# A change to a kernel

A Trainium2 kernel in raw Bass. Each change is traced through the code before it is run; then its result is given, and at the end why.

## The inputs

From the reference program:

~~~python
kernel_name = 'mk_prb_d1_jaxref_r8_b47a8b'
~~~

The reference program's inputs, by name, type and shape:

~~~text
L0_attn_query: float32 [2, 512, 256]
L0_attn_w_q: float32 [256, 2048]
L0_attn_b_q: float32 [2048]
L0_attn_w_k: float32 [256, 2048]
L0_attn_b_k: float32 [2048]
L0_attn_w_v: float32 [256, 2048]
L0_attn_b_v: float32 [2048]
L0_attn_w_o: float32 [2048, 256]
L0_attn_b_o: float32 [256]
L0_ffn_gate_w: float32 [60, 256]
L0_ffn_shared_gate_w: float32 [1, 256]
L0_ffn_w13: float32 [60, 352, 256]
L0_ffn_w2: float32 [60, 256, 176]
L0_ffn_se_gate_up_w: float32 [1408, 256]
L0_ffn_se_down_w: float32 [256, 704]
~~~

## The kernel

This version passes the check below. Parts that the changes do not touch are left out, as marked.

~~~python
from contextlib import ExitStack
# ... lines 2 to 7 stand in the diff
ALU = mybir.AluOpType
ACT = mybir.ActivationFunctionType
AX = mybir.AxisListType
P = 128
BATCH, SEQ, D = 2, 512, 256
TOK = BATCH * SEQ
TT = TOK // P
QT = SEQ // P
HC = D // P
NH, HD = 16, 128
UNITS = BATCH * NH
E, TOPK, I = 60, 4, 176
IH = I // 2
SHARED = 4
SCALE = float(HD) ** -0.5
MASKED = -1e10
# ... lines 24 to 33 stand in the diff
    with ExitStack() as ctx:
        def sb(name, shape, dt=F32):
            return ctx.enter_context(nc.sbuf_tensor(name, shape, dt))
        def sem(name):
            return ctx.enter_context(nc.semaphore(name))
        x_slots = nc.dram_tensor("x_slots", [TILES * P, D], F32)
        y_slots = nc.dram_tensor("y_slots", [TILES * P, D], F32)
        banks = [ctx.enter_context(nc.psum_tensor(f"bank{k}", [P, 512], F32)) for k in range(8)]
# ... lines 42 to 111 stand in the diff
        y_st = [sem(f"y_st{k}") for k in range(RING)]
# ... lines 113 to 122 stand in the diff
            sem("rt_" + n) for n in ("shift", "exp", "chosen", "ntile", "owner"))
        count_ps, start_ps, owner_ps = sem("count_ps"), sem("start_ps"), sem("owner_ps")
        slots_rdy, owners_rdy, sgate_rdy = sem("slots_rdy"), sem("owners_rdy"), sem("sgate_rdy")
        s_h, s_sil, s_hid, s_hTp, s_hT, s_y, s_acc = (
            sem("s_" + n) for n in ("h", "sil", "hid", "hTp", "hT", "y", "acc"))
# ... lines 128 to 137 stand in the diff
        def _(sp):
# ... lines 139 to 147 stand in the diff
                if due(i - RING + 1):
                    sp.wait_ge(e_xTp, i - RING + 1)
                if due(i - RING + 1):
                    sp.wait_ge(e_h, i - RING + 1)
                if due(i - RING + 1):
                    sp.wait_ge(e_y, i - RING + 1)
                e = sp.value_load(owners[0:1, bass.ds(i, 1)], min_val=0, max_val=E - 1)
                sp.dma_start(x_t[:, k, :], x_slots[bass.ds(i * P, P), :]).then_inc(ld_tile[k], 16)
                sp.dma_start(wup[:, k, :], w_up[bass.ds(e, 1)].rearrange("s p n -> p (s n)")).then_inc(ld_tile[k], 16)
                sp.dma_start(wdn[:, k, :], w_down[bass.ds(e, 1)].rearrange("s p n -> p (s n)")).then_inc(ld_tile[k], 16)
            for i in range(RING):
                load_tile(i, i)
            with sp.Fori(1, TILES // RING) as n:
                for k in range(RING):
                    load_tile(n * RING + k, k)
            for i in range(TILES // RING * RING, TILES):
# ... lines 164 to 182 stand in the diff
            for t in range(TT):
                sp.wait_ge(total, t + 1)
                sp.dma_start(out[t * P:(t + 1) * P, :], acc[:, t, :]).then_inc(out_st, 16)
            sp.wait_ge(out_st, 16 * TT)
        def combine(pool, n):
            t, j = divmod(n, TOPK)
            weight = top[:, t, j:j + 1]
            sums_before = (TOPK - 1) * t + max(j - 1, 0)
            pool.wait_ge(fetched[n % 4], 16 * (n // 4 + 1))
            if due(sums_before):
                pool.wait_ge(summed, sums_before)
            into = moe[:, t, :] if j == 0 else part[:, :]
            pool.tensor_scalar(into, got[:, n % 4, :], weight, None, ALU.mult).then_inc(scaled, 1)
            if j:
                pool.wait_ge(scaled, n + 1)
                pool.tensor_tensor(moe[:, t, :], moe[:, t, :], part[:, :], ALU.add).then_inc(summed, 1)
        @block.gpsimd
        def _(pool):
            pool.memset(zeros[:, :], 0.0).then_inc(const0, 1)
            pool.memset(ident[:, :], 0.0).then_inc(const1, 1)
            pool.memset(identb[:, :], 0.0).then_inc(const1, 1)
            pool.memset(maskb[:, :], 0.0).then_inc(const1, 1)
            pool.memset(earlier[:, :], 1.0).then_inc(const1, 1)
            pool.memset(upto[:, :], 1.0).then_inc(const1, 1)
            pool.memset(onesb[:, :], 1.0).then_inc(const1, 1)
            pool.wait_ge(const1, 6)
            for m in (ident, identb):
                pool.affine_select(out=m[:, :], in_=m[:, :], compare_op=ALU.not_equal, fill=1.0,
                                   base=0, pattern=[[-1, P]], channel_multiplier=1).then_inc(const2, 1)
            pool.affine_select(out=maskb[:, :], in_=maskb[:, :], compare_op=ALU.is_ge, fill=MASKED / SCALE,
                               base=0, pattern=[[-1, P]], channel_multiplier=1).then_inc(const2, 1)
            pool.affine_select(out=earlier[:, :], in_=earlier[:, :], compare_op=ALU.is_ge, fill=0.0,
                               base=-1, pattern=[[1, P]], channel_multiplier=-1).then_inc(const2, 1)
            pool.affine_select(out=upto[:, :], in_=upto[:, :], compare_op=ALU.is_ge, fill=0.0,
# ... lines 217 to 244 stand in the diff
            for n in range(2 * HC):
                c, g = n % HC, n // HC
                for m in range(4):
                    t = 4 * g + m
                    pe.wait_ge(xn_rdy, t + 1)
                    ins = pe.transpose(banks[n][:, m * P:(m + 1) * P], xn[:, t, c * P:(c + 1) * P], ident[:, :])
                ins.then_inc(xnT_ps, 1)
            pe.wait_ge(xnT_rdy, 4)
            pe.wait_ge(ld_gates, 16)
            for t in range(TT):
                for c in range(HC):
# ... lines 256 to 261 stand in the diff
                    pe.matmul(banks[5][:, t * E:(t + 1) * E], (earlier if s == t else onesb)[:, :],
                              chosen[:, s, :], start=s == 0, stop=s == t)
# ... lines 264 to 269 stand in the diff
            pe.wait_ge(rt_owner, 1)
            pe.matmul(banks[6][0:1, 0:P], ownerb[:, :], identb[:, :], start=True, stop=True).then_inc(owner_ps, 1)
            pe.wait_ge(ld_shared, 32)
            last = SHARED * TT - 1
            def s_step(k, q, t):
# ... lines 275 to 308 left out
            pe.wait_ge(s_acc, last + 1)
            def e_step(i, j):
# ... lines 311 to 330 left out
                if not static or 0 <= i + 2 < TILES:
                    k, b = (j + 2) % RING, j % 2
                    if static:
                        pe.wait_ge(ld_tile[k], 48 * ((i + 2) // RING + 1))
                    else:
                        pe.wait_ge(ld_tile[k], 48 * (1 + (j + 2) // RING) + (i - j) * (48 // RING))
# ... lines 337 to 341 left out
                if not static or 0 <= i - 1 < TILES:
# ... lines 343 to 345 left out
                    if due(i - 2):
                        pe.wait_ge(e_yc, i - 2)
                    for c in range(2):
                        ins = pe.matmul(banks[6 + b][:, 0:D], hT[:, b, c * P:(c + 1) * P],
                                        wdn[:, k, c * D:(c + 1) * D], start=c == 0, stop=c == 1)
# ... lines 351 to 405 stand in the diff
                                               prob[:, P_AT[q] + k * P:P_AT[q] + (k + 1) * P], ident[:, :])
                            at += P
                    ins.then_inc(a_tp, 1)
# ... lines 409 to 415 stand in the diff
                    elif h == 0:
                        pe.wait_ge(a_vs, u + 3 + g)
                    else:
# ... lines 419 to 437 stand in the diff
                    project(u + 1, (j + 1) % 4, n + (j == 3))
                if exists(u, UNITS):
                    transposes(u)
                if exists(u - 1, UNITS):
                    output(u - 1, (j - 1) % 4, n - (j == 0))
                if exists(u + 1, UNITS):
                    scores(u + 1)
                if exists(u, UNITS):
                    weigh(u, j)
            run_units(pe, a_step)
        @block.scalar
# ... lines 449 to 463 stand in the diff
            act.activation(sgate[:, :], logits[:, :, E:E + 1].rearrange("p t a -> p (t a)"), ACT.Exp,
                           scale=-1.0).then_inc(sg_exp, 1)
            def s_step(k, t):
                if exists(k + 1, SHARED * TT):
                    b = (t + 1) % 2
# ... lines 469 to 471 left out
                    act.activation(sil[:, b, :], banks[b][:, 0:I], ACT.Silu).then_inc(s_sil, 1)
                if exists(k, SHARED * TT):
# ... lines 474 to 477 left out
                    act.activation(hT[:, b, :], banks[2 + b][0:IH, 0:2 * P], ACT.Copy).then_inc(s_hT, 1)
            run_shared(act, lambda k, q, t: s_step(k, t))
            def e_step(i, j):
                if exists(i + 1, TILES):
# ... lines 482 to 485 left out
                    act.activation(sil[:, b, :], banks[b][:, 0:I], ACT.Silu).then_inc(e_sil, 1)
                if exists(i, TILES):
# ... lines 488 to 491 left out
                    act.activation(hT[:, b, :], banks[2 + b][0:IH, 0:2 * P], ACT.Copy).then_inc(e_hT, 1)
                if exists(i - 2, TILES):
                    k = (j - 2) % RING
                    if due(i - 1):
                        act.wait_ge(e_yc, i - 1)
                    act.dma_start(y_slots[bass.ds((i - 2) * P, P), :], y_sb[:, k, :]).then_inc(y_st[k], 16)
# ... lines 498 to 532 stand in the diff
            chain = [0]
            def link(ins):
                chain[0] += 1
                ins.then_inc(dve_chain, 1)
                dve.wait_ge(dve_chain, chain[0])
# ... lines 538 to 544 left out
            dve.tensor_scalar(vareps[:, :], mv[:, :, 1], EPS, None, ALU.add).then_inc(var_rdy, 1)
            dve.wait_ge(root_rdy, 1)
            link(dve.reciprocal(rstd[:, :], root[:, :]))
            link(dve.tensor_tensor(root[:, :], rstd[:, :], rstd[:, :], ALU.mult))
            link(dve.tensor_tensor(root[:, :], root[:, :], vareps[:, :], ALU.mult))
            link(dve.tensor_scalar(root[:, :], root[:, :], -0.5, 1.5, ALU.mult, ALU.add))
            link(dve.tensor_tensor(rstd[:, :], rstd[:, :], root[:, :], ALU.mult))
            for t in range(TT):
# ... lines 553 to 560 stand in the diff
            dve.wait_ge(const2, 7)
            link(dve.tensor_reduce(lmax[:, :], logits, AX.X, ALU.max))
            dve.tensor_tensor(shifted[:, :, :], logits, lmax[:, :, None].to_broadcast(over), ALU.subtract).then_inc(rt_shift, 1)
            dve.wait_ge(rt_exp, 1)
            link(dve.tensor_reduce(psum_e[:, :], probs[:, :, :], AX.X, ALU.add))
# ... lines 566 to 574 left out
            for j in range(TOPK):
                ins = dve.tensor_tensor(onehot[:, j], iota_e[:, None, :].to_broadcast(over),
                                        topf[:, :, j:j + 1].to_broadcast(over), ALU.is_equal)
            link(ins)
            for j in range(2):
# ... lines 580 to 585 stand in the diff
            dve.tensor_scalar(ntileb[:, :], ntile[:, :], ROUND, None, ALU.subtract).then_inc(rt_ntile, 1)
            dve.wait_ge(start_ps, 1)
            link(dve.tensor_scalar(ends[:, :], banks[7][:, 64:64 + E], iota_p[:, 0:1], None, ALU.is_le))
            link(dve.tensor_reduce(owner[:, :], ends[:, :], AX.X, ALU.add))
            dve.tensor_scalar(ownerb[:, :], owner[:, :], float(E - 1), None, ALU.min).then_inc(rt_owner, 1)
# ... lines 591 to 596 left out
            dve.tensor_copy(slot[:, :, :], slotf[:, :, :]).then_inc(slots_rdy, 1)
            dve.wait_ge(owner_ps, 1)
            dve.tensor_copy(owners[:, :], banks[6][0:1, 0:P]).then_inc(owners_rdy, 1)
            dve.wait_ge(sg_exp, 1)
            link(dve.tensor_scalar(sgate[:, :], sgate[:, :], 1.0, None, ALU.add))
            dve.reciprocal(sgate[:, :], sgate[:, :]).then_inc(sgate_rdy, 1)
            dve.wait_ge(sgate_rdy, 1)
            dve.wait_ge(acc_init, 1)
            def s_step(k, t):
                if exists(k + 1, SHARED * TT):
# ... lines 607 to 610 left out
                    dve.tensor_tensor(hid[:, b, :], sil[:, b, :], banks[b][:, I:2 * I], ALU.mult).then_inc(s_hid, 1)
                if exists(k - 1, SHARED * TT):
# ... lines 613 to 617 left out
                    dve.scalar_tensor_tensor(out=acc[:, t0, :], in0=banks[6 + b][:, 0:D], scalar=sgate[:, t0:t0 + 1],
                                             in1=acc[:, t0, :], op0=ALU.mult, op1=ALU.add).then_inc(s_acc, 1)
            run_shared(dve, lambda k, q, t: s_step(k, t))
            def e_step(i, j):
                if exists(i + 1, TILES):
# ... lines 623 to 626 left out
                    dve.tensor_tensor(hid[:, b, :], sil[:, b, :], banks[b][:, I:2 * I], ALU.mult).then_inc(e_hid, 1)
                if exists(i + 2, TILES):
# ... lines 629 to 632 left out
                    dve.tensor_copy(xT[:, b, :], banks[4 + b][:, 0:HC * P]).then_inc(e_xT, 1)
                if exists(i - 1, TILES):
                    b, k = (j - 1) % 2, (j - 1) % RING
                    if due(i):
                        dve.wait_ge(e_y, i)
                    if isinstance(i, int):
                        if due(16 * ((i - 1) // RING)):
                            dve.wait_ge(y_st[k], 16 * ((i - 1) // RING))
                    else:
# ... lines 642 to 678 stand in the diff
                        for m in range(2):
                            q = 2 * g + m
                            to = acc[:, (j0 // 2) * QT + q, :]
                            ins = dve.scalar_tensor_tensor(out=to, in0=banks[6 + g][:, m * D:(m + 1) * D],
                                                           scalar=rsum[:, j0 % 2, q:q + 1], in1=to,
                                                           op0=ALU.mult, op1=ALU.add)
# ... lines 685 to 696 stand in the diff
            for t in range(TT):
                dve.tensor_tensor(acc[:, t, :], acc[:, t, :], moe[:, t, :], ALU.add).then_inc(total, 1)
def exists(index, count):
    return not isinstance(index, int) or 0 <= index < count
# ... lines 701 to 727 left out
def kernel(L0_attn_query, L0_attn_w_q, L0_attn_b_q, L0_attn_w_k, L0_attn_b_k, L0_attn_w_v, L0_attn_b_v,
# ... lines 729 to 738 left out
    w_qk = f(np.concatenate([by_head(L0_attn_w_q).reshape(NH, P, HC * HD), by_head(L0_attn_w_k).reshape(NH, P, HC * HD),
                             column(L0_attn_b_q), column(L0_attn_b_k)], axis=2))
    w_v = f(np.asarray(L0_attn_w_v).reshape(HC, P, NH // 2, 2 * HD).transpose(2, 1, 0, 3).reshape(NH // 2, P, HC * 2 * HD))
    w_o = f(np.asarray(L0_attn_w_o).reshape(NH, HD, D))
    gate_up = np.asarray(L0_ffn_se_gate_up_w).reshape(2, SHARED, I, D).transpose(1, 0, 2, 3).reshape(SHARED, 2 * I, D)
    down = np.asarray(L0_ffn_se_down_w).reshape(D, SHARED, I).transpose(1, 0, 2)
    up_all = np.concatenate([np.asarray(L0_ffn_w13), gate_up])
    down_all = np.concatenate([np.asarray(L0_ffn_w2), down])
    w_up = f(up_all.transpose(0, 2, 1).reshape(E + SHARED, HC, P, 2 * I).transpose(0, 2, 1, 3).reshape(E + SHARED, P, HC * 2 * I))
    w_down = f(down_all.transpose(0, 2, 1).reshape(E + SHARED, 2, IH, D).transpose(0, 2, 1, 3).reshape(E + SHARED, IH, 2 * D))
# ... lines 749 to 755 stand in the diff
    args = [nc.dram_tensor(name, a.shape, mybir.dt.from_np(a.dtype), kind="ExternalInput").ap() for name, a in arrays.items()]
    out = nc.dram_tensor("out", (TOK, D), F32, kind="ExternalOutput").ap()
    layer_kernel(nc, *args, out)
    r = run_bass_kernel_spmd(nc, [arrays], core_ids=[0])
    return r.results[0]["out"].reshape(BATCH, SEQ, D)
~~~

## The check

Each version is built for the chip and then run in the instruction-level simulator with its race detector on. The run must end, and the outputs must be finite and agree with the reference within bounds. A version can fail by a data race, a semaphore race, a deadlock, NaN or inf, wrong values, a read of memory that it has not written, or a refusal by the build. The simulator fills memory that was never written with NaN and refuses most reads of bytes that still belong to an earlier tile.

## Change 1, to the kernel above

~~~diff
--- before.py
+++ after.py
@@ -2,6 +2,7 @@
 import concourse.bass as bass
 from concourse import mybir
 F32 = mybir.dt.float32
+F32R = mybir.dt.float32r
 BF16 = mybir.dt.bfloat16
 I32 = mybir.dt.int32
 U32 = mybir.dt.uint32
@@ -24,10 +25,17 @@
 EPS = 1e-5
 TILES = (TOK * TOPK + E * (P - 1)) // P
 RING = 8
+ZERO_PARTS = 16
 ROUND = 1.5 * 2 ** 23
-P_AT = {0: 0, 2: 128, 1: 512, 3: 768}
-PT_AT = {0: 0, 1: 512, 3: 896, 2: 1024}
-PCOLS = 1280
+P_AT = (0, P, 3 * P, 6 * P)
+PCOLS = 10 * P
+PT_AT = {0: 0, 3: 4 * P, 1: 6 * P, 2: 9 * P}
+PT_COLS = 11 * P
+PT_FROM = (0, P, 2 * P, 2 * P)
+SCORES = ((0, 0, 0, 2 * P), (1, 0, 2 * P, 2 * P), (2, 1, 0, 3 * P), (3, 2, 0, 4 * P))
+TRANSPOSED = ((3, 0, PT_AT[0], 4 * P), (4, 0, PT_AT[3] + P, 4 * P), (1, 0, PT_AT[2], 2 * P))
+PASSES = ((1, 0), (0, 1), (0, 0))
+HI, LO = 0, 1
 def due(count):
     return not isinstance(count, int) or count > 0
 def layer_kernel(nc, x, w_qk, w_v, w_o, b_v, b_o, gates, w_up, w_down, out):
@@ -42,70 +50,83 @@
         ident = sb("ident", [P, P])
         identb = sb("identb", [P, P], BF16)
         maskb = sb("maskb", [P, P], BF16)
-        earlier = sb("earlier", [P, P], BF16)
-        upto = sb("upto", [P, P], BF16)
-        onesb = sb("onesb", [P, P], BF16)
-        iota_e = sb("iota_e", [P, E])
-        iota_p = sb("iota_p", [P, 1])
-        zeros = sb("zeros", [P, TILES * D // 8])
-        x_sb = sb("x_sb", [P, TT, D])
-        xn = sb("xn", [P, TT, D])
-        xnT = sb("xnT", [P, HC, TOK])
         acc = sb("acc", [P, TT, D])
         moe = sb("moe", [P, TT, D])
-        bo_sb = sb("bo_sb", [P, D])
-        bv_sb = sb("bv_sb", [P, NH * HD])
-        stats = sb("stats", [P, TT, 6])
-        mv = sb("mv", [P, TT, 2])
-        rstd = sb("rstd", [P, TT])
-        vareps = sb("vareps", [P, TT])
-        root = sb("root", [P, TT])
-        gates_sb = sb("gates_sb", [P, HC, E + 1])
-        lmax = sb("lmax", [P, TT])
-        shifted = sb("shifted", [P, TT, E])
-        probs = sb("probs", [P, TT, E])
-        psum_e = sb("psum_e", [P, TT])
+        xnT_r = sb("xnT_r", [P, 2, HC, TOK], F32R)
         top = sb("top", [P, TT, 8])
-        topi = sb("topi", [P, TT, 8], U32)
-        topf = sb("topf", [P, TT, 8])
-        onehot = sb("onehot", [P, TOPK, TT, E])
-        pair = sb("pair", [P, 2, TT, E])
-        chosen = sb("chosen", [P, TT, E], BF16)
-        ntile = sb("ntile", [E, P])
-        ntileb = sb("ntileb", [E, P], BF16)
-        ends = sb("ends", [P, E])
-        base = sb("base", [P, E])
-        place = sb("place", [P, TT, E])
-        slotf = sb("slotf", [P, TOPK, TT])
         slot = sb("slot", [P, TOPK, TT], I32)
-        owner = sb("owner", [P, 1])
-        ownerb = sb("ownerb", [P, 1], BF16)
-        owners = sb("owners", [1, P], I32)
-        sgate = sb("sgate", [P, TT])
-        wup_sh = sb("wup_sh", [P, SHARED, HC * 2 * I])
-        wdn_sh = sb("wdn_sh", [IH, SHARED, 2 * D])
-        x_t = sb("x_t", [P, RING, D])
-        wup = sb("wup", [P, RING, HC * 2 * I])
-        wdn = sb("wdn", [IH, RING, 2 * D])
-        xT = sb("xT", [P, 2, HC * P])
-        sil = sb("sil", [P, 2, I])
-        hid = sb("hid", [P, 2, I])
-        hT = sb("hT", [IH, 2, 2 * P])
         y_sb = sb("y_sb", [P, RING, D])
         got = sb("got", [P, 4, D])
         part = sb("part", [P, D])
-        wqk_sb = sb("wqk_sb", [P, 2, 2 * HC * HD + 2])
-        wv_sb = sb("wv_sb", [P, HC * 2 * HD])
-        wo_sb = sb("wo_sb", [P, 2, D])
-        qT = sb("qT", [P, SEQ])
-        kT = sb("kT", [P, SEQ])
-        v_sb = sb("v_sb", [P, 2, QT, 2 * HD])
-        prob = sb("prob", [P, PCOLS])
-        probT = sb("probT", [P, PCOLS])
-        oT = sb("oT", [P, SEQ])
+        wqk_in = sb("wqk_in", [P, 2, 2 * HC * HD + 2])
+        wv_in = sb("wv_in", [P, HC * 2 * HD])
+        wo_in = sb("wo_in", [P, 2, D])
+        bias_qk = sb("bias_qk", [P, 2, 2])
+        wqk_r = sb("wqk_r", [P, 2, 2, 2 * HC * HD], F32R)
+        wv_r = sb("wv_r", [P, 2, HC * 2 * HD], F32R)
+        wo_r = sb("wo_r", [P, 2, 2, D], F32R)
         nmax = sb("nmax", [P, 2, QT])
+        nmaxs = sb("nmaxs", [P, 2, QT])
         sums = sb("sums", [P, 2, QT])
         rsum = sb("rsum", [P, 2, QT])
+        early = ExitStack()
+        def sb1(name, shape, dt=F32):
+            return early.enter_context(nc.sbuf_tensor(name, shape, dt))
+        earlier = sb1("earlier", [P, P], BF16)
+        upto = sb1("upto", [P, P], BF16)
+        onesb = sb1("onesb", [P, P], BF16)
+        iota_e = sb1("iota_e", [P, E])
+        iota_p = sb1("iota_p", [P, 1])
+        zeros = sb1("zeros", [P, TILES * D // ZERO_PARTS])
+        x_sb = sb1("x_sb", [P, TT, D])
+        xn = sb1("xn", [P, TT, D])
+        xnT = sb1("xnT", [P, HC, TOK])
+        bo_sb = sb1("bo_sb", [P, D])
+        bvT = sb1("bvT", [P, NH])
+        stats = sb1("stats", [P, TT, 6])
+        mv = sb1("mv", [P, TT, 2])
+        rstd = sb1("rstd", [P, TT])
+        vareps = sb1("vareps", [P, TT])
+        root = sb1("root", [P, TT])
+        gates_sb = sb1("gates_sb", [P, HC, E + 1])
+        lmax = sb1("lmax", [P, TT])
+        shifted = sb1("shifted", [P, TT, E])
+        probs = sb1("probs", [P, TT, E])
+        psum_e = sb1("psum_e", [P, TT])
+        topi = sb1("topi", [P, TT, 8], U32)
+        topf = sb1("topf", [P, TT, 8])
+        onehot = sb1("onehot", [P, TOPK, TT, E])
+        pair = sb1("pair", [P, 2, TT, E])
+        chosen = sb1("chosen", [P, TT, E], BF16)
+        ntile = sb1("ntile", [E, P])
+        ntileb = sb1("ntileb", [E, P], BF16)
+        ends = sb1("ends", [P, E])
+        base = sb1("base", [P, E])
+        place = sb1("place", [P, TT, E])
+        slotf = sb1("slotf", [P, TOPK, TT])
+        owner = sb1("owner", [P, 1])
+        ownerb = sb1("ownerb", [P, 1], BF16)
+        owners = sb1("owners", [1, P], I32)
+        sgate = sb1("sgate", [P, TT])
+        wup_sh = sb1("wup_sh", [P, SHARED, HC * 2 * I])
+        wdn_sh = sb1("wdn_sh", [IH, SHARED, 2 * D])
+        x_t = sb1("x_t", [P, RING, D])
+        wup = sb1("wup", [P, RING, HC * 2 * I])
+        wdn = sb1("wdn", [IH, RING, 2 * D])
+        xT = sb1("xT", [P, 2, HC * P])
+        sil = sb1("sil", [P, 2, I])
+        hid = sb1("hid", [P, 2, I])
+        hT = sb1("hT", [IH, 2, 2 * P])
+        wo_all = wup[:, :, :].rearrange("p k n -> p (k n)")[:, 0:NH * D]
+        early.close()
+        qT_r = sb("qT_r", [P, 2, SEQ], F32R)
+        kT_r = sb("kT_r", [P, 2, SEQ], F32R)
+        v_r = sb("v_r", [P, 2, 2, QT, 2 * HD], F32R)
+        prob = sb("prob", [P, PCOLS])
+        probT_r = sb("probT_r", [P, 2, PT_COLS], F32R)
+        oT_r = sb("oT_r", [P, 2, SEQ], F32R)
+        def value(ap):
+            return ap.bitcast(F32)
         ld_x, ld_gates, ld_bias, ld_shared = sem("ld_x"), sem("ld_gates"), sem("ld_bias"), sem("ld_shared")
         zeroed, scattered, out_st = sem("zeroed"), sem("scattered"), sem("out_st")
         ld_tile = [sem(f"ld_tile{k}") for k in range(RING)]
@@ -113,10 +134,14 @@
         fetched = [sem(f"fetched{k}") for k in range(4)]
         ld_qk = [sem(f"ld_qk{k}") for k in range(2)]
         ld_o = [sem(f"ld_o{k}") for k in range(2)]
-        ld_v = sem("ld_v")
+        ld_v, ld_wo_all = sem("ld_v"), sem("ld_wo_all")
+        split_qk = [sem(f"split_qk{k}") for k in range(2)]
+        split_o = [sem(f"split_o{k}") for k in range(2)]
+        split_v, split_hi, bias_cp = sem("split_v"), sem("split_hi"), sem("bias_cp")
         const0, const1, const2 = sem("const0"), sem("const1"), sem("const2")
         dve_chain, xn_rdy = sem("dve_chain"), sem("xn_rdy")
         var_rdy, root_rdy = sem("var_rdy"), sem("root_rdy")
+        bias_ps, xnT_hi, xnT_lo = sem("bias_ps"), sem("xnT_hi"), sem("xnT_lo")
         xnT_ps, xnT_rdy, acc_init = sem("xnT_ps"), sem("xnT_rdy"), sem("acc_init")
         gate_ps, sg_exp = sem("gate_ps"), sem("sg_exp")
         rt_shift, rt_exp, rt_chosen, rt_ntile, rt_owner = (
@@ -128,10 +153,11 @@
         e_xTp, e_xT, e_h, e_sil, e_hid, e_hTp, e_hT, e_y, e_yc = (
             sem("e_" + n) for n in ("xTp", "xT", "h", "sil", "hid", "hTp", "hT", "y", "yc"))
         scaled, summed = sem("scaled"), sem("summed")
-        a_q, a_k, a_v, a_qs, a_ks, a_vs = (sem("a_" + n) for n in ("q", "k", "v", "qs", "ks", "vs"))
-        a_s, a_max, a_exp, a_tp, a_pt, a_ptd, a_pv, a_ot = (
-            sem("a_" + n) for n in ("s", "max", "exp", "tp", "pt", "ptd", "pv", "ot"))
-        a_rs, a_out, a_acc = sem("a_rs"), sem("a_out"), sem("a_acc")
+        a_q, a_k, a_v, a_qh, a_kh, a_vh, a_qs, a_ks, a_vs = (
+            sem("a_" + n) for n in ("q", "k", "v", "qh", "kh", "vh", "qs", "ks", "vs"))
+        a_s, a_mx, a_max, a_exp, a_tp, a_pth, a_pt, a_pv, a_oth, a_ot = (
+            sem("a_" + n) for n in ("s", "mx", "max", "exp", "tp", "pth", "pt", "pv", "oth", "ot"))
+        a_rs, a_out, a_acc, pad_rdy = sem("a_rs"), sem("a_out"), sem("a_acc"), sem("pad_rdy")
         total = sem("total")
         block = ctx.enter_context(nc.Block())
         @block.sync
@@ -139,9 +165,11 @@
             sp.dma_start(x_sb[:, :, :], x.rearrange("(t p) d -> p t d", p=P)).then_inc(ld_x, 16)
             sp.dma_start(gates_sb[:, :, :], gates).then_inc(ld_gates, 16)
             sp.dma_start(bo_sb[:, :], b_o.to_broadcast([P, D])).then_inc(ld_bias, 16)
-            sp.dma_start(bv_sb[:, :], b_v.to_broadcast([P, NH * HD])).then_inc(ld_bias, 16)
+            sp.dma_start(bvT[:, :], b_v).then_inc(ld_bias, 16)
+            sp.dma_start(wo_all.rearrange("p (h n) -> p h n", n=D), w_o.rearrange("h p n -> p h n")).then_inc(ld_wo_all, 16)
             sp.dma_start(wup_sh[:, :, :], w_up[E:E + SHARED].rearrange("s p n -> p s n")).then_inc(ld_shared, 16)
             sp.dma_start(wdn_sh[:, :, :], w_down[E:E + SHARED].rearrange("s p n -> p s n")).then_inc(ld_shared, 16)
+            sp.wait_ge(bias_ps, 1)
             sp.wait_ge(owners_rdy, 1)
             sp.wait_ge(scattered, 16 * TOPK * TT)
             def load_tile(i, k):
@@ -164,19 +192,16 @@
                 load_tile(i, i % RING)
             def load_pair(n):
                 for h in range(2):
-                    if due(4 * n - 1 + h):
-                        sp.wait_ge(a_qs, 4 * n - 1 + h)
-                    if due(4 * n - 1 + h):
-                        sp.wait_ge(a_ks, 4 * n - 1 + h)
-                    sp.dma_start(wqk_sb[:, h, :], w_qk[bass.ds(2 * n + h, 1)].rearrange("s p n -> p (s n)")).then_inc(ld_qk[h], 16)
-                    if h == 0:
-                        if due(4 * n):
-                            sp.wait_ge(a_v, 4 * n)
-                        sp.dma_start(wv_sb[:, :], w_v[bass.ds(n, 1)].rearrange("s p n -> p (s n)")).then_inc(ld_v, 16)
+                    if due(n):
+                        sp.wait_ge(split_qk[h], n)
+                    sp.dma_start(wqk_in[:, h, :], w_qk[bass.ds(2 * n + h, 1)].rearrange("s p n -> p (s n)")).then_inc(ld_qk[h], 16)
+                if due(n):
+                    sp.wait_ge(split_v, n)
+                sp.dma_start(wv_in[:, :], w_v[bass.ds(n, 1)].rearrange("s p n -> p (s n)")).then_inc(ld_v, 16)
                 for h in range(2):
-                    if due(2 * (4 * n - 1 + h)):
-                        sp.wait_ge(a_out, 2 * (4 * n - 1 + h))
-                    sp.dma_start(wo_sb[:, h, :], w_o[bass.ds(2 * n + h, 1)].rearrange("s p n -> p (s n)")).then_inc(ld_o[h], 16)
+                    if due(n):
+                        sp.wait_ge(split_o[h], n)
+                    sp.dma_start(wo_in[:, h, :], w_o[bass.ds(2 * n + h, 1)].rearrange("s p n -> p (s n)")).then_inc(ld_o[h], 16)
             load_pair(0)
             with sp.Fori(1, NH // 2) as n:
                 load_pair(n)
@@ -217,28 +242,47 @@
                                base=0, pattern=[[1, P]], channel_multiplier=-1).then_inc(const2, 1)
             pool.iota(iota_e[:, :], pattern=[[1, E]], base=0, channel_multiplier=0, allow_small_or_imprecise_dtypes=True).then_inc(const2, 1)
             pool.iota(iota_p[:, :], pattern=[[1, 1]], base=0, channel_multiplier=1, allow_small_or_imprecise_dtypes=True).then_inc(const2, 1)
-            pool.wait_ge(zeroed, 16 * 8)
+            pool.wait_ge(zeroed, 16 * ZERO_PARTS)
             pool.wait_ge(slots_rdy, 1)
             for t in range(TT):
                 for j in range(TOPK):
                     pool.indirect_dma_start(
                         out=x_slots[:, :], out_offset=bass.IndirectOffsetOnAxis(ap=slot[:, j, t:t + 1], axis=0),
                         in_=xn[:, t, :], in_offset=None).then_inc(scattered, 16)
-            for k in range(RING):
-                pool.wait_ge(y_st[k], 16 * ((TILES - 1 - k) // RING + 1))
-            n = 0
-            for t in range(TT):
+            def split(source, hi, lo, n, done):
+                pool.tensor_copy(hi, source).then_inc(split_hi, 1)
+                pool.wait_ge(split_hi, n + 1)
+                pool.tensor_tensor(lo, source, value(hi), ALU.subtract).then_inc(done, 1)
+            for n in range(NH // 2):
+                for h in range(2):
+                    pool.wait_ge(ld_qk[h], 16 * n + 16)
+                    if due(n):
+                        pool.wait_ge(a_k, 4 * n - 1 + h)
+                        pool.wait_ge(a_qs, 4 * n - 1 + h)
+                        pool.wait_ge(a_ks, 4 * n - 1 + h)
+                    pool.tensor_copy(bias_qk[:, h, :], wqk_in[:, h, 4 * HD:4 * HD + 2]).then_inc(bias_cp, 1)
+                    split(wqk_in[:, h, 0:4 * HD], wqk_r[:, h, HI, :], wqk_r[:, h, LO, :], 5 * n + h, split_qk[h])
+                    if h == 0:
+                        pool.wait_ge(ld_v, 16 * n + 16)
+                        if due(n):
+                            pool.wait_ge(a_v, 4 * n)
+                        split(wv_in[:, :], wv_r[:, HI, :], wv_r[:, LO, :], 5 * n + 2, split_v)
+                for h in range(2):
+                    pool.wait_ge(ld_o[h], 16 * n + 16)
+                    if due(n):
+                        pool.wait_ge(a_out, 2 * (4 * n - 1 + h))
+                    split(wo_in[:, h, :], wo_r[:, h, HI, :], wo_r[:, h, LO, :], 5 * n + 3 + h, split_o[h])
+                if n == 0:
+                    for k in range(RING):
+                        pool.wait_ge(y_st[k], 16 * ((TILES - 1 - k) // RING + 1))
                 for j in range(TOPK):
-                    if due(n - 3):
-                        pool.wait_ge(scaled, n - 3)
+                    if due(n):
+                        pool.wait_ge(scaled, TOPK * (n - 1) + j + 1)
                     pool.indirect_dma_start(
-                        out=got[:, n % 4, :], out_offset=None, in_=y_slots[:, :],
-                        in_offset=bass.IndirectOffsetOnAxis(ap=slot[:, j, t:t + 1], axis=0)).then_inc(fetched[n % 4], 16)
-                    if n >= 2:
-                        combine(pool, n - 2)
-                    n += 1
-            for m in (n - 2, n - 1):
-                combine(pool, m)
+                        out=got[:, j, :], out_offset=None, in_=y_slots[:, :],
+                        in_offset=bass.IndirectOffsetOnAxis(ap=slot[:, j, n:n + 1], axis=0)).then_inc(fetched[j], 16)
+                for j in range(TOPK):
+                    combine(pool, TOPK * n + j)
         @block.tensor
         def _(pe):
             pe.wait_ge(const2, 7)
@@ -256,6 +300,12 @@
                     ins = pe.matmul(banks[4][:, t * 64:t * 64 + E + 1], xnT[:, c, t * P:(t + 1) * P],
                                     gates_sb[:, c, :], start=c == 0, stop=c == HC - 1)
             ins.then_inc(gate_ps, 1)
+            pe.wait_ge(ld_wo_all, 16)
+            pe.wait_ge(ld_bias, 32)
+            for h in range(NH):
+                ins = pe.matmul(banks[7][:, 256:512], bvT[:, h:h + 1].to_broadcast([P, P]),
+                                wo_all[:, h * D:(h + 1) * D], start=h == 0, stop=h == NH - 1)
+            ins.then_inc(bias_ps, 1)
             pe.wait_ge(rt_chosen, 1)
             for t in range(TT):
                 for s in range(t + 1):
@@ -264,6 +314,7 @@
             for t in range(TT):
                 ins = pe.matmul(banks[6][0:E, 0:P], chosen[:, t, :], onesb[:, :], start=t == 0, stop=t == TT - 1)
             ins.then_inc(count_ps, 1)
+            pe.wait_ge(acc_init, 1)
             pe.wait_ge(rt_ntile, 1)
             pe.matmul(banks[7][:, 0:E], ntileb[:, :], earlier[0:E, 0:E], start=True, stop=True)
             pe.matmul(banks[7][:, 64:64 + E], ntileb[:, :], upto[0:E, 0:E], start=True, stop=True).then_inc(start_ps, 1)
@@ -351,55 +402,55 @@
                     ins.then_inc(e_y, 1)
             run_tiles(pe, e_step)
             pe.wait_ge(e_yc, TILES)
+            def three(out_, stationary, moving, first=True, last=True):
+                for m, (a, b) in enumerate(PASSES):
+                    ins = pe.matmul(out_, stationary(a), moving(b), start=first and m == 0, stop=last and m == 2)
+                return ins
             def project(u, j, n):
                 h, b = j % 2, j // 2
-                pe.wait_ge(ld_qk[h], 16 * n + 16)
+                pe.wait_ge(split_qk[h], n + 1)
                 for which, done in ((0, a_q), (1, a_k)):
                     if isinstance(u, int) and u == 1:
                         pe.wait_ge(a_vs, 1 + which)
                     elif isinstance(u, int) and u == 2:
                         pe.wait_ge((a_qs, a_ks)[which], 2)
-                    else:
-                        if due(2 * (u - 3) + 1 + which):
-                            pe.wait_ge(a_acc, 2 * (u - 3) + 1 + which)
+                    elif due(u):
+                        pe.wait_ge(a_acc, 2 * (u - 3) + 1 + which)
                     for c in range(HC):
                         at = (which * HC + c) * HD
-                        ins = pe.matmul(banks[6 + which][:, :], wqk_sb[:, h, at:at + HD],
-                                        xnT[:, c, b * SEQ:(b + 1) * SEQ], start=c == 0, stop=c == HC - 1)
+                        ins = three(banks[6 + which][:, :], lambda a: wqk_r[:, h, a, at:at + HD],
+                                    lambda a: xnT_r[:, a, c, b * SEQ:(b + 1) * SEQ], c == 0, c == HC - 1)
                     ins.then_inc(done, 1)
                 if h == 0:
-                    pe.wait_ge(ld_v, 16 * n + 16)
+                    pe.wait_ge(split_v, n + 1)
                     for g in range(2):
                         pe.wait_ge((a_qs, a_ks)[g], u + 1)
                         for m in range(2):
                             t = b * QT + 2 * g + m
                             for c in range(HC):
-                                ins = pe.matmul(banks[6 + g][:, m * 2 * HD:(m + 1) * 2 * HD],
-                                                xnT[:, c, t * P:(t + 1) * P],
-                                                wv_sb[:, c * 2 * HD:(c + 1) * 2 * HD], start=c == 0, stop=c == HC - 1)
+                                ins = three(banks[6 + g][:, m * 2 * HD:(m + 1) * 2 * HD],
+                                            lambda a: xnT_r[:, a, c, t * P:(t + 1) * P],
+                                            lambda a: wv_r[:, a, c * 2 * HD:(c + 1) * 2 * HD], c == 0, c == HC - 1)
                         ins.then_inc(a_v, 1)
             def scores(u):
                 pe.wait_ge(a_qs, u + 1)
                 pe.wait_ge(a_ks, u + 1)
-                if due(3 * u):
+                if due(u):
                     pe.wait_ge(a_exp, 3 * u)
-                if due(2 * u):
-                    pe.wait_ge(a_pt, 2 * u)
-                for q, bank, at in ((0, 0, 0), (2, 0, P), (1, 1, 0), (3, 2, 0)):
-                    keys = (q + 1) * P
-                    pe.matmul(banks[bank][:, at:at + keys], qT[:, q * P:(q + 1) * P], kT[:, 0:keys],
-                              start=True, stop=False)
-                    ins = pe.matmul(banks[bank][:, at + q * P:at + keys], identb[:, :], maskb[:, :],
+                    pe.wait_ge(a_pt, 3 * u)
+                for q, bank, at, keys in SCORES:
+                    three(banks[bank][:, at:at + keys], lambda a: qT_r[:, a, q * P:(q + 1) * P],
+                          lambda a: kT_r[:, a, 0:keys], last=False)
+                    ins = pe.matmul(banks[bank][:, at + q * P:at + (q + 1) * P], identb[:, :], maskb[:, :],
                                     start=False, stop=True)
                     if q:
                         ins.then_inc(a_s, 1)
             def transposes(u):
                 pe.wait_ge(a_exp, 3 * u + 3)
-                if due(2 * u):
-                    pe.wait_ge(a_pt, 2 * u)
                 if due(u):
-                    pe.wait_ge(a_ptd, u)
-                for bank, at, keys in ((3, 0, (0,)), (4, 0, (1, 3)), (1, 2 * P, (2,))):
+                    pe.wait_ge(a_pt, 3 * u)
+                for bank, keys in ((3, (0,)), (4, (3, 1)), (1, (2,))):
+                    at = 0
                     for k in keys:
                         for q in range(k, QT):
                             ins = pe.transpose(banks[bank][:, at:at + P],
@@ -409,7 +460,7 @@
             def output(u, j, n):
                 h = j % 2
                 pe.wait_ge(a_ot, u + 1)
-                pe.wait_ge(ld_o[h], 16 * n + 16)
+                pe.wait_ge(split_o[h], n + 1)
                 for g in range(2):
                     if isinstance(u, int) and u + 2 >= UNITS:
                         pe.wait_ge(a_acc, 2 * u - 1 + g)
@@ -419,19 +470,21 @@
                         pe.wait_ge((a_qs, a_ks)[g], u + 3)
                     for m in range(2):
                         q = 2 * g + m
-                        ins = pe.matmul(banks[6 + g][:, m * D:(m + 1) * D], oT[:, q * P:(q + 1) * P],
-                                        wo_sb[:, h, :], start=True, stop=True)
+                        ins = three(banks[6 + g][:, m * D:(m + 1) * D], lambda a: oT_r[:, a, q * P:(q + 1) * P],
+                                    lambda a: wo_r[:, h, a, :])
                     ins.then_inc(a_out, 1)
             def weigh(u, j):
                 h, b = j % 2, j // 2
-                pe.wait_ge(a_pt, 2 * u + 2)
-                pe.wait_ge(a_ptd, u + 1)
+                pe.wait_ge(a_pt, 3 * u + 3)
                 pe.wait_ge(a_vs, u + 2 - h)
                 if due(u):
                     pe.wait_ge(a_ot, u)
+                else:
+                    pe.wait_ge(pad_rdy, 1)
                 for k in range(QT):
-                    ins = pe.matmul(banks[5][:, k * P:SEQ], v_sb[:, b, k, h * HD:(h + 1) * HD],
-                                    probT[:, PT_AT[k]:PT_AT[k] + SEQ - k * P], start=k == 0, stop=k == QT - 1)
+                    cols = SEQ - PT_FROM[k]
+                    ins = three(banks[5][:, PT_FROM[k]:SEQ], lambda a: v_r[:, a, b, k, h * HD:(h + 1) * HD],
+                                lambda a: probT_r[:, a, PT_AT[k]:PT_AT[k] + cols], k == 0, k == QT - 1)
                 ins.then_inc(a_pv, 1)
             def a_step(u, j, n):
                 if exists(u + 1, UNITS):
@@ -449,15 +502,17 @@
         def _(act):
             act.wait_ge(const0, 1)
             flat = x_slots.rearrange("(p r) d -> p (r d)", p=P)
-            width = TILES * D // 8
-            for k in range(8):
+            width = TILES * D // ZERO_PARTS
+            for k in range(ZERO_PARTS):
                 act.dma_start(flat[:, k * width:(k + 1) * width], zeros[:, :]).then_inc(zeroed, 16)
             act.wait_ge(var_rdy, 1)
             act.activation(root[:, :], vareps[:, :], ACT.Sqrt).then_inc(root_rdy, 1)
             for n in range(2 * HC):
                 c, g = n % HC, n // HC
                 act.wait_ge(xnT_ps, n + 1)
-                act.activation(xnT[:, c, g * 4 * P:(g + 1) * 4 * P], banks[n][:, :], ACT.Copy).then_inc(xnT_rdy, 1)
+                cols = slice(g * 4 * P, (g + 1) * 4 * P)
+                act.activation(xnT[:, c, cols], banks[n][:, :], ACT.Copy).then_inc(xnT_rdy, 1)
+                act.activation(xnT_r[:, HI, c, cols], banks[n][:, :], ACT.Copy).then_inc(xnT_hi, 1)
             act.wait_ge(rt_shift, 1)
             act.activation(probs[:, :, :], shifted[:, :, :], ACT.Exp).then_inc(rt_exp, 1)
             logits = banks[4][:, :].rearrange("p (t e) -> p t e", e=64)
@@ -498,35 +553,42 @@
             run_tiles(act, e_step)
             def a_step(u, j, n):
                 if exists(u + 1, UNITS):
-                    h = (j + 1) % 2
+                    h, b = (j + 1) % 2, ((j + 1) % 4) // 2
+                    if due(u + 1):
+                        act.wait_ge(a_s, 3 * (u + 1))
+                    act.wait_ge(a_q, u + 2)
+                    act.activation(qT_r[:, HI, :], banks[6][:, :], ACT.Identity, bias=bias_qk[:, h, 0:1]).then_inc(a_qh, 1)
                     act.wait_ge(a_k, u + 2)
-                    if due(3 * (u + 1)):
-                        act.wait_ge(a_s, 3 * (u + 1))
-                    act.activation(kT[:, :], banks[7][:, :], ACT.Identity,
-                                   bias=wqk_sb[:, h, 4 * HD + 1:4 * HD + 2]).then_inc(a_ks, 1)
+                    act.activation(kT_r[:, HI, :], banks[7][:, :], ACT.Identity, bias=bias_qk[:, h, 1:2]).then_inc(a_kh, 1)
+                    if h == 0:
+                        if due(u - 1):
+                            act.wait_ge(a_pv, u - 1)
+                        for g in range(2):
+                            act.wait_ge(a_v, u + 2 + g)
+                            act.activation(v_r[:, HI, b, 2 * g:2 * g + 2, :].rearrange("p t n -> p (t n)"),
+                                           banks[6 + g][:, :], ACT.Copy).then_inc(a_vh, 1)
                 if exists(u, UNITS):
-                    act.wait_ge(a_tp, 3 * u + 1)
                     if due(u):
                         act.wait_ge(a_pv, u)
-                    act.activation(probT[:, 0:SEQ], banks[3][:, :], ACT.Copy).then_inc(a_pt, 1)
-                    act.wait_ge(a_tp, 3 * u + 3)
-                    act.activation(probT[:, 2 * SEQ:PCOLS], banks[1][:, 2 * P:SEQ], ACT.Copy).then_inc(a_pt, 1)
+                    for m, (bank, at, to, cols) in enumerate(TRANSPOSED):
+                        act.wait_ge(a_tp, 3 * u + 1 + m)
+                        act.activation(probT_r[:, HI, to:to + cols], banks[bank][:, at:at + cols], ACT.Copy).then_inc(a_pth, 1)
                 if exists(u + 1, UNITS):
                     b = (j + 1) % 2
-                    if due(3 * (u + 1)):
+                    if due(u + 1):
                         act.wait_ge(a_tp, 3 * (u + 1))
-                    for q, bank, at in ((0, 0, 0), (2, 0, P), (1, 1, 0), (3, 2, 0)):
-                        act.wait_ge(a_max, 3 * (u + 1) + 1 + bank)
+                    act.wait_ge(a_max, u + 2)
+                    for q, bank, at, _ in SCORES:
                         keys = (q + 1) * P
                         ins = act.activation(prob[:, P_AT[q]:P_AT[q] + keys], banks[bank][:, at:at + keys], ACT.Exp,
-                                             bias=nmax[:, b, q:q + 1], accum_out=sums[:, b, q:q + 1])
+                                             bias=nmaxs[:, b, q:q + 1], scale=SCALE, accum_out=sums[:, b, q:q + 1])
                         if q:
                             ins.then_inc(a_exp, 1)
                 if exists(u, UNITS):
                     act.wait_ge(a_pv, u + 1)
-                    if due(2 * u):
+                    if due(u):
                         act.wait_ge(a_out, 2 * u)
-                    act.activation(oT[:, :], banks[5][:, :], ACT.Copy).then_inc(a_ot, 1)
+                    act.activation(oT_r[:, HI, :], banks[5][:, :], ACT.Copy).then_inc(a_oth, 1)
             run_units(act, a_step)
         @block.vector
         def _(dve):
@@ -553,8 +615,13 @@
                 dve.tensor_scalar(xn[:, t, :], x_sb[:, t, :], mv[:, t, 0:1], rstd[:, t:t + 1],
                                   ALU.subtract, ALU.mult).then_inc(xn_rdy, 1)
             dve.wait_ge(ld_bias, 32)
-            dve.tensor_tensor(acc[:, :, :], x_sb[:, :, :], bo_sb[:, None, :].to_broadcast([P, TT, D]),
-                              ALU.add).then_inc(acc_init, 1)
+            link(dve.tensor_tensor(acc[:, :, :], x_sb[:, :, :], bo_sb[:, None, :].to_broadcast([P, TT, D]), ALU.add))
+            for n in range(2 * HC):
+                c, g = n % HC, n // HC
+                cols = slice(g * 4 * P, (g + 1) * 4 * P)
+                dve.wait_ge(xnT_hi, n + 1)
+                dve.tensor_tensor(xnT_r[:, LO, c, cols], banks[n][:, :], value(xnT_r[:, HI, c, cols]),
+                                  ALU.subtract).then_inc(xnT_lo, 1)
             logits = banks[4][:, :].rearrange("p (t e) -> p t e", e=64)[:, :, 0:E]
             over = [P, TT, E]
             dve.wait_ge(gate_ps, 1)
@@ -580,6 +647,9 @@
                 ins = dve.tensor_tensor(pair[:, j], onehot[:, 2 * j], onehot[:, 2 * j + 1], ALU.add)
             link(ins)
             dve.tensor_tensor(chosen[:, :, :], pair[:, 0], pair[:, 1], ALU.add).then_inc(rt_chosen, 1)
+            dve.wait_ge(bias_ps, 1)
+            dve.tensor_tensor(acc[:, :, :], acc[:, :, :], banks[7][:, None, 256:512].to_broadcast([P, TT, D]),
+                              ALU.add).then_inc(acc_init, 1)
             dve.wait_ge(count_ps, 1)
             link(dve.tensor_scalar(ntile[:, :], banks[6][0:E, 0:P], float(P - 1), 1.0 / P, ALU.add, ALU.mult))
             link(dve.tensor_scalar(ntile[:, :], ntile[:, :], -(P - 1) / (2.0 * P), ROUND, ALU.add, ALU.add))
@@ -642,37 +712,35 @@
                         dve.wait_ge(y_st[k], (i - j) * (16 // RING) - (16 if j == 0 else 0))
                     dve.tensor_copy(y_sb[:, k, :], banks[6 + b][:, 0:D]).then_inc(e_yc, 1)
             run_tiles(dve, e_step)
+            for a in (HI, LO):
+                ins = dve.memset(value(probT_r[:, a, PT_AT[3]:PT_AT[3] + P]), 0.0)
+            ins.then_inc(pad_rdy, 1)
             def a_step(u, j, n):
                 if exists(u + 1, UNITS):
-                    j1, n1 = (j + 1) % 4, n + (j == 3)
+                    j1 = (j + 1) % 4
                     h, b = j1 % 2, j1 // 2
-                    dve.wait_ge(a_q, u + 2)
-                    if due(3 * (u + 1)):
-                        dve.wait_ge(a_s, 3 * (u + 1))
-                    dve.tensor_scalar(qT[:, :], banks[6][:, :], wqk_sb[:, h, 4 * HD:4 * HD + 1], SCALE,
-                                      ALU.add, ALU.mult).then_inc(a_qs, 1)
+                    for which, (hi_done, to, done) in enumerate(((a_qh, qT_r, a_qs), (a_kh, kT_r, a_ks))):
+                        dve.wait_ge(hi_done, u + 2)
+                        dve.scalar_tensor_tensor(out=to[:, LO, :], in0=banks[6 + which][:, :],
+                                                 scalar=bias_qk[:, h, which:which + 1], in1=value(to[:, HI, :]),
+                                                 op0=ALU.add, op1=ALU.subtract).then_inc(done, 1)
                     if h == 0:
-                        if due(u - 1):
-                            dve.wait_ge(a_pv, u - 1)
-                        bias = bv_sb[:, bass.ds(n1 * 2 * HD, 2 * HD)]
                         for g in range(2):
-                            dve.wait_ge(a_v, u + 2 + g)
-                            for m in range(2):
-                                ins = dve.tensor_tensor(v_sb[:, b, 2 * g + m, :], banks[6 + g][:, m * 2 * HD:(m + 1) * 2 * HD],
-                                                        bias, ALU.add)
-                            ins.then_inc(a_vs, 1)
+                            dve.wait_ge(a_vh, u + 2 + g)
+                            tiles = slice(2 * g, 2 * g + 2)
+                            dve.tensor_tensor(v_r[:, LO, b, tiles, :], banks[6 + g][:, :].rearrange("p (t n) -> p t n", t=2),
+                                              value(v_r[:, HI, b, tiles, :]), ALU.subtract).then_inc(a_vs, 1)
                 if exists(u, UNITS):
-                    dve.wait_ge(a_tp, 3 * u + 2)
-                    if due(u):
-                        dve.wait_ge(a_pv, u)
-                    dve.tensor_copy(probT[:, SEQ:2 * SEQ], banks[4][:, :]).then_inc(a_ptd, 1)
+                    for m, (bank, at, to, cols) in enumerate(TRANSPOSED):
+                        dve.wait_ge(a_pth, 3 * u + 1 + m)
+                        dve.tensor_tensor(probT_r[:, LO, to:to + cols], banks[bank][:, at:at + cols],
+                                          value(probT_r[:, HI, to:to + cols]), ALU.subtract).then_inc(a_pt, 1)
                     dve.wait_ge(a_exp, 3 * u + 3)
                     dve.reciprocal(rsum[:, j % 2, :], sums[:, j % 2, :]).then_inc(a_rs, 1)
                 if exists(u - 1, UNITS):
                     j0 = (j - 1) % 4
-                    if due(u):
-                        dve.wait_ge(a_rs, u)
-                    if due(2 * (u - 1)):
+                    dve.wait_ge(a_rs, u)
+                    if due(u - 1):
                         dve.wait_ge(a_acc, 2 * (u - 1))
                     for g in range(2):
                         dve.wait_ge(a_out, 2 * (u - 1) + 1 + g)
@@ -685,12 +753,16 @@
                         ins.then_inc(a_acc, 1)
                 if exists(u + 1, UNITS):
                     b = (j + 1) % 2
-                    for q, bank, at in ((0, 0, 0), (2, 0, P), (1, 1, 0), (3, 2, 0)):
+                    for q, bank, at, _ in SCORES:
                         dve.wait_ge(a_s, 3 * (u + 1) + 1 + bank)
                         ins = dve.tensor_reduce(nmax[:, b, q:q + 1], banks[bank][:, at:at + (q + 1) * P],
                                                 AX.X, ALU.max, negate=True)
-                        if q:
-                            ins.then_inc(a_max, 1)
+                    ins.then_inc(a_mx, 1)
+                    dve.wait_ge(a_mx, u + 2)
+                    dve.tensor_scalar(nmaxs[:, b, :], nmax[:, b, :], SCALE, None, ALU.mult).then_inc(a_max, 1)
+                if exists(u, UNITS):
+                    dve.wait_ge(a_oth, u + 1)
+                    dve.tensor_tensor(oT_r[:, LO, :], banks[5][:, :], value(oT_r[:, HI, :]), ALU.subtract).then_inc(a_ot, 1)
             run_units(dve, a_step)
             dve.wait_ge(summed, (TOPK - 1) * TT)
             dve.wait_ge(a_acc, 2 * UNITS)
@@ -749,7 +821,7 @@
     gates = f(np.concatenate([np.asarray(L0_ffn_gate_w), np.asarray(L0_ffn_shared_gate_w)]).T.reshape(HC, P, E + 1).transpose(1, 0, 2))
     arrays = {
         "x": f(np.asarray(L0_attn_query).reshape(TOK, D)), "w_qk": w_qk, "w_v": w_v, "w_o": w_o,
-        "b_v": f(np.asarray(L0_attn_b_v).reshape(1, NH * HD)), "b_o": f(np.asarray(L0_attn_b_o).reshape(1, D)),
+        "b_v": f(np.asarray(L0_attn_b_v).reshape(NH, HD).T), "b_o": f(np.asarray(L0_attn_b_o).reshape(1, D)),
         "gates": gates, "w_up": w_up, "w_down": w_down,
     }
     nc = bacc.Bacc("TRN2", target_bir_lowering=False, num_devices=1)
~~~

### Trace

1. The hunks in order.
 - Constants: F32R, ZERO_PARTS=16, new P_AT/PT_AT/PCOLS/PT_COLS/PT_FROM, SCORES, TRANSPOSED, PASSES.
 - Buffers: hi/lo pairs in F32R; an `early` stack closed before `qT_r`…`oT_r`, so these share bytes with early buffers; `wo_all` is a view of `wup`.
 - Semaphores: split_qk/split_o/split_v/split_hi, bias_cp, bias_ps, xnT_hi/lo, a_qh/kh/vh/mx/pth/oth, pad_rdy, ld_wo_all; a_ptd goes.
 - SP: bvT and wo_all loads, wait on bias_ps; load_pair waits on split_*.
 - Pool: `split` helper, a loop of 8 doing splits, gathers and combines.
 - PE: bias matmul in bank 7, wait on acc_init, three-pass matmuls, new score and transpose placement.
 - ACT: 16 zero stores, HI copies, exp with scale. DVE: LO subtractions, bias add, pad memset, nmaxs.
 - Host: b_v transposed.

2. Do the 16 zero stores cover x_slots? TILES = (4096+7620)//128 = 91. Width is 91*256/16 = 1456, and 16*1456 = 23296 = 91*256. Pool waits 256 on zeroed. Covered.

3. Does the space fit? Persistent buffers come to about 72 KB, early ones to about 128 KB, near 200,000 bytes in all. About 208 KiB (212,992 bytes) is usable per the Trainium skill's SBUF page, and the margin is over 5 KiB. The late set is 4096+4096+16384+5120+11264+4096 = 45056 bytes, which lies over `earlier` through most of `onehot`.

4. Can a late write meet an early reader? ACT writes qT_r only after a_q, which PE raises after `pe.wait_ge(e_yc, TILES)`. The tile loads behind that waited for scattered, hence zeroed. The pad memset falls on bo_sb, topi/topf and the start of onehot, whose readers are DVE instructions far earlier. The rings x_t, wup and wdn lie above byte 45056. Ordered.

5. Is wo_all overwritten before PE reads it? It needs 4096 of wup's 5632 columns. SP has `sp.wait_ge(bias_ps, 1)` before load_tile, and PE waits ld_wo_all 16 and ld_bias 32. Bank 7 columns 256:512 are read by DVE before acc_init, and PE waits for acc_init before writing ntileb results to bank 7. That closes both directions.

6. The score layout: q0 bank 0 0:256, q1 bank 0 256:512, q2 bank 1 0:384, q3 bank 2 0:512. The mask covers at+qP, one tile each. a_s rises for q=1,2,3, matching 3(u+1)+1+bank. Scale: exp(SCALE*s - SCALE*max), with the mask at MASKED/SCALE before scaling. The arithmetic holds.

7. probT: k=0 at 0..512; pad 512..640; k=3 at 640..768; k=1 at 768..1152; k=2 at 1152..1408. Bank 4 is filled with key 3 first, then 1, the order of the copy. weigh for k=3 starts at output column 256 and reads 256 columns from 512, pad included; pad_rdy gates unit 0. Correct.

8. Could ACT and DVE meet in one bank? Each LO subtraction waits on its HI semaphore (xnT_hi, a_qh, a_kh, a_vh, a_pth, a_oth), while ACT moves to another bank. In the attention phase, refills by PE wait on a_qs/a_ks, a_vs, a_exp, a_pt, a_ot or a_acc. The exps wait for a_max = u+2, after all four reductions. No pair is left open in the printed lines.

9. The Pool splits. The helper is
 `pool.tensor_copy(hi, source).then_inc(split_hi, 1)`
 `pool.wait_ge(split_hi, n + 1)`
 `pool.tensor_tensor(lo, source, value(hi), ALU.subtract).then_inc(done, 1)`.
 The indices passed are `5 * n + h` for qk, `5 * n + 2` for v, `5 * n + 3 + h` for o. Does the call order match 0,1,2,3,4? The v split stands under `if h == 0:` inside `for h in range(2)`, so the order is qk h=0, v, qk h=1, o h=0, o h=1.

10. Run by hand for n=0. The wait for ld_qk[0] 16 passes once SP issues load_pair(0), which has no split waits at n=0. Split qk 0 has index 0: the copy takes split_hi to 1, the wait is ≥1, it passes, and split_qk[0] becomes 1. The wait for ld_v 16 then passes. Split v has index 2: the copy takes split_hi to 2, and the wait is `split_hi >= 3`.

11. Can any other increment bring split_hi to 3? Its only printed increment is the tensor_copy in `split`, on Pool. The next such copy, index 1 for qk h=1, comes after the blocked wait in Pool's own stream. No other printed engine touches split_hi; bias_cp is a separate semaphore. The value stays 2 against 3, so Pool stops for good.

12. The consequences: split_v never rises, so PE stops in project(0) at `pe.wait_ge(split_v, n + 1)`. SP stops in load_pair(1) at split_qk[1] ≥ 1, or just before it. ACT waits for a_v 1, and DVE for a_vh 1. Pool issues no gathers, so summed never reaches 24 and the out stores never start. The run cannot end.

13. Would the later trips have been fine? The a_k/a_qs/a_ks bounds 4n-1+h, a_v 4n and a_out 2(4n-1+h) match the last readers of each pair, and the gather bound 4(n-1)+j+1 matches scaled. They are never reached.

14. Could something fail before the hang? Steps 4, 5 and 8 found no race in the earlier work. The least certain item is whether the build accepts the F32 memset view of the F32R pad, on which the Trainium skill does not say. The hang in steps 10 and 11 occurs on every schedule, since the wait precedes, in one queue, the only increment that could meet it. The forecast is a deadlock on Pool at the first v split.

Verdict before the run: it deadlocks (chance of passing: 3 in 100).

### Result

The version deadlocked.

~~~text
DeadlockException: Deadlock detected!
simulate(): machine quiescent with 36 timeline(s) still parked — deadlock:
  core 0 I-2145: parked on SemWait { wait: SyncWait { sync_type: semaphore, id: 137, ant_name: Some("split_v"), wait_mode: sem_ge_imm, wait_value: Some(1), wait_reg: None }, receive_overhead_ns: 12 }
  core 0 I-3732: parked on SemWait { wait: SyncWait { sync_type: semaphore, id: 186, ant_name: Some("a_v"), wait_mode: sem_ge_imm, wait_value: Some(1), wait_reg: None }, receive_overhead_ns: 8 }
  core 0 I-4577: parked on SemWait { wait: SyncWait { sync_type: semaphore, id: 189, ant_name: Some("a_vh"), wait_mode: sem_ge_imm, wait_value: Some(1), wait_reg: None }, receive_overhead_ns: 7 }
[cut]
~~~

## Trying a fix

Steps 9 to 11 found this fault. `split_v` 1, `a_v` 1 and `a_vh` 1 in the cut message are its downstream waits. The repair must number splits in call order: qk 0, v 1, qk 2, o 3 and 4, per `n`.

~~~diff
--- before.py
+++ after.py
@@ -262,10 +262,10 @@
                         pool.wait_ge(a_ks, 4 * n - 1 + h)
                     pool.tensor_copy(bias_qk[:, h, :], wqk_in[:, h, 4 * HD:4 * HD + 2]).then_inc(bias_cp, 1)
-                    split(wqk_in[:, h, 0:4 * HD], wqk_r[:, h, HI, :], wqk_r[:, h, LO, :], 5 * n + h, split_qk[h])
+                    split(wqk_in[:, h, 0:4 * HD], wqk_r[:, h, HI, :], wqk_r[:, h, LO, :], 5 * n + 2 * h, split_qk[h])
                     if h == 0:
                         pool.wait_ge(ld_v, 16 * n + 16)
                         if due(n):
                             pool.wait_ge(a_v, 4 * n)
-                        split(wv_in[:, :], wv_r[:, HI, :], wv_r[:, LO, :], 5 * n + 2, split_v)
+                        split(wv_in[:, :], wv_r[:, HI, :], wv_r[:, LO, :], 5 * n + 1, split_v)
                 for h in range(2):
                     pool.wait_ge(ld_o[h], 16 * n + 16)
~~~

Each wait on `split_hi` now asks for exactly the copies issued so far, so each subtraction follows its own high copy and none waits for a later one. The order of the splits and all buffers stay as they were. The risk is what the hang hid: the whole attention phase with its overlapping late buffers and the split values has not yet run. The printed counts for `a_k`, `a_v`, `a_out` and `scaled` agree, so a pass is likely. Chance of passing: 85 in 100.

The patched version passed the check.

The pass confirms that the two changed indices remove the stall and that the attention phase ends with values within bounds; the patched version was not run on a chip. The try said that the whole attention phase had not yet run, which is too wide: PE's parked wait for `split_v` 1 stands after the first q and k projections in `project`, and the waits of ACT and DVE for `a_v` 1 and `a_vh` 1 stand after their work on those projections, so the hung run had begun the phase. The patch cures the fault. It adds no wait and gives up no overlap and no part of the change. The o indices `5 * n + 3 + h` already fitted the call order. The two edits were run together, so neither is proven alone.

## Why change 1 failed

The deciding rule comes from the code: a wait cannot be met by an increment queued behind it on the same engine, so an index above the number of splits already issued hangs Pool; an index below it lets the wait pass before the split's own copy is counted. The index must therefore equal that number. Before the change there was no `split` and no `split_hi`; PE read the loaded weights directly. The chip would hang as well (not run), since the semaphore arithmetic is the same.

The trace in hindsight. The forecast was right. Steps 9 to 11 decided it, and step 12 named the parked waits that the message prints. Step 13 checks later bounds but omits that the qk h=1 split, with index `5 * n + h`, waits at n=0 for 2 when its own copy brings the count to 3, so that wait would not have held its subtraction back. The patched version settles the doubt of step 14 about the F32 memset view for the build and simulator, and bears out the overlay, bias and bank checks of steps 4, 5 and 8 there.

To carry over. When a helper waits for a running count built from an index its caller passes, list the calls in executed order, including those nested under a condition in a loop, and compare each index with the number of increments already issued.
